# A change to a kernel

A Trainium2 kernel in raw Bass. Each change is traced through the code before it is run; then its result is given, and at the end why.

## The inputs

From the reference program:

~~~python
kernel_name = 'mk_vit_tower_cls_d1_tok_img4096_r4_869221'
~~~

The reference program's inputs, by name, type and shape:

~~~text
x: float32 [32, 128, 64, 2]
cls_tok: float32 [1, 1, 1024]
L0_tok_log_dt: float32 [128]
L0_tok_B: float32 [128, 64, 2]
L0_tok_inv_A_real: float32 [128, 64]
L0_tok_A_imag: float32 [128, 64]
L0_attn_Wq: float32 [1024, 1024]
L0_attn_Wk: float32 [256, 1024]
L0_attn_Wv: float32 [256, 1024]
L0_attn_Wo: float32 [1024, 1024]
L0_ffn_w: float32 [1024, 1024]
L0_ffn_b: float32 [1024]
~~~

## The kernel

This version passes the check below. Parts that the changes do not touch are left out, as marked.

~~~python
from contextlib import ExitStack
from dataclasses import dataclass
import math
from typing import Any
import numpy as np
import concourse.bass as bass
from concourse import mybir
F32 = mybir.dt.float32
F32R = mybir.dt.float32r
BF16 = mybir.dt.bfloat16
I32 = mybir.dt.int32
ALU = mybir.AluOpType
ACT = mybir.ActivationFunctionType
AX = mybir.AxisListType
P = 128
NB = 32
NH = 128
NS = 64
L = 1024
JB = 8
PB = L // JB
HEADS, HKV, DH = 32, 8, 32
GQ = HEADS // HKV
HALVES = HEADS // 16
EC = L // P
KV = HKV * DH
QKV = L + 2 * KV
NBLK = QKV // 512
# ... lines 29 to 34 left out
NCP = NH // CP
# ... lines 36 to 71 left out
def shifted(tile, k):
    m, p = tile
    q = p + k
    return m + q // 2, q % 2
def number(tile):
    return 2 * tile[0] + tile[1]
def nth(tile):
    return number(tile) + 1
def fixed(tile):
    return isinstance(tile[0], int)
def at(tile, n):
    return fixed(tile) and number(tile) == n
def exists(tile, count):
    return not fixed(tile) or 0 <= number(tile) < count
def has_rows(tile):
    return not fixed(tile) or -1 <= number(tile) < NB
def last_rows(tile):
    return at(tile, -1)
def at_least(eng, sem, value):
    if isinstance(value, int) and value <= 0:
        return
    eng.wait_ge(sem, value)
def columns(shape, dtype):
    return int(np.prod(shape)) * mybir.dt.size(dtype) // 4
ARENA = 52016
W_BLOCK = 2 * EC * BK
MIX = (
# ... lines 99 to 111 left out
MIX_LOOP = (("yb", 8192, (2, CP, PB), F32), ("ho", 44096, (2, CH, 2 * PB), F32), ("cls_sb", 48192, (L,), F32))
WEIGHTS = tuple((f"w_{part}{b}", W_BLOCK * b + EC * BK * i, (EC, BK), F32R)
                for b in range(NBLK) for i, part in enumerate(("hi", "lo")))
RAW = (("raw2", 31808, (4, L), F32), ("raw1", 35904, (4, L), F32), ("raw0", 40000, (4, L), F32))
W_PREP = (("w_raw", 36928, (4, L), F32), ("wq", 50496, (2, L), BF16))
ATTENTION = (
    ("xT_hi", 24576, (2, EC, P + 2), F32R), ("xT_lo", 26656, (2, EC, P + 2), F32R),
    ("hbuf", 28736, (2, L), F32), ("xn", 30784, (L,), F32), ("sm", 31808, (2, GQ, P), F32),
    ("qT", 32832, (HALVES, GQ, P), F32), ("kT", 33856, (2, HALVES, P), F32), ("v_sb", 34368, (2, KV), F32),
# ... lines 121 to 127 stand in the diff
    ("ya", 6144, (2, L), F32), ("wo_hi", 8192, (EC, L), F32R), ("wo_lo", 16384, (EC, L), F32R),
    ("cT_hi", 24576, (2, EC, P), F32R), ("cT_lo", 26624, (2, EC, P), F32R), ("ctx_in", 28736, (2, L), F32),
    ("h_in0", 30784, (L,), F32), ("bias_sb", 32832, (L,), F32),
# ... lines 131 to 135 left out
def overlaid(nc, ctx, *layouts):
    tensors = {}
    for i, layout in enumerate(layouts):
        with ExitStack() as placed:
            end = 0
            for name, first, shape, dtype in layout:
                assert first >= end and first % 8 == 0, name
                if first > end:
                    placed.enter_context(nc.sbuf_tensor(f"gap{i}_{end}", [P, first - end], F32))
# ... lines 145 to 147 left out
    ctx.enter_context(nc.sbuf_tensor("arena", [P, ARENA], F32))
    return tensors
def overlaid_banks(nc, ctx, *layouts):
# ... lines 151 to 155 left out
    ctx.enter_context(nc.psum_tensor("banks", [P, 8, BK], F32))
# ... lines 157 to 177 left out
def mix_stage(nc, ctx, x, log_dt, B, inv_A, A_im, consts, h_dram, sbuf, psum, cst, ident_b, half_c, less_magic,
# ... lines 179 to 181 left out
    def sem(name):
        return ctx.enter_context(nc.semaphore("mix_" + name))
# ... lines 184 to 194 left out
    ps = [psum[f"mix_ps{i}"] for i in range(OUT_BANKS)]
    g_ps = psum["mix_g"]
    ident = cst[:, C_ID:C_ID + P]
# ... lines 198 to 209 left out
    turned = sem("turned")
# ... lines 211 to 226 left out
    def sync(sp, load_cls, load_last_rows):
        sp.dma_start(o["x"][:, 0:NS], inv_A).then_inc(in_loaded, 16)
        sp.dma_start(o["x"][:, NS:NS + 1], log_dt.rearrange("(h a) -> h a", a=1)).then_inc(in_loaded, 16)
        sp.dma_start(aim[:], A_im).then_inc(in_loaded, 16)
        sp.dma_start(cst[:], consts[:, 0:C_KEEP]).then_inc(cst_loaded, 16)
        sp.dma_start(cst_mix[:], consts[:, C_KEEP:C_ALL]).then_inc(cst_loaded, 16)
        for r in range(XR):
            sp.dma_start(xin[:, 4 * r:4 * r + 4], x[4 * r:4 * r + 4].rearrange("c h n r -> h c n r")
                         ).then_inc(x_loaded[r], 16)
        sp.dma_start(bin_[:], B).then_inc(b_loaded, 16)
        load_next(sp)
        for k in range(NCP):
            for half in range(2):
                if (k, half) == (0, 1):
                    sp.wait_ge(products, 1)
                    load_cls(sp)
                sp.wait_ge(rows_out, unit(k, half, PAIRS))
                if (k, half) == (NCP - 1, 1):
                    load_last_rows(sp, ho[:, half, CH - 1, :], range(0, 2))
                for j in range(JB // 2):
                    h0 = k * CP + half * CH
                    sp.dma_start(h_dram[0:NB, h0:h0 + CH, 2 * j * PB:2 * (j + 1) * PB],
                                 ho[NB * j:NB * j + NB, half, :, :]).then_inc(rows_stored[half], 16)
# ... lines 250 to 278 left out
        for r, (kind, i) in enumerate(TURNS):
# ... lines 280 to 387 left out
    def vector(v):
# ... lines 389 to 393 left out
        V = nc.vector
# ... lines 395 to 498 left out
        for k in range(1, NCP):
            coefficients(k, 0)
            powers(k)
            if k + 1 < NCP:
# ... lines 503 to 511 stand in the diff
    TAIL = (-1, 1)
    def sem(name):
        return ctx.enter_context(nc.semaphore("att_" + name))
# ... lines 515 to 517 left out
    ident = cst[:, C_ID:C_ID + P]
    cls_sb, w_raw, wq, wq8 = sbuf["cls_sb"], sbuf["w_raw"], sbuf["wq"], sbuf["wq8"]
    xT_hi, xT_lo, hbuf, xn, sm = sbuf["xT_hi"], sbuf["xT_lo"], sbuf["hbuf"], sbuf["xn"], sbuf["sm"]
# ... lines 521 to 530 stand in the diff
    h_end_in = sem("h_end_in")
    v0_out = shared["v0_out"]
# ... lines 533 to 537 left out
    turned = sem("turned")
    hi_done = sem("hi_done")
    lo_done = sem("lo_done")
    ROUNDS = [("w", i) for i in range(EC)] + [("x", i) for i in range(XROUNDS)] + \
             [("w", i) for i in range(EC, NBLK * EC)]
    R_MIX, R_ALL = EC, len(ROUNDS)
# ... lines 544 to 549 left out
    quantised = sem("quantised")
    w_turned = sem("w_turned")
    w_stored = sem("w_stored")
    scales_out = shared["scales_out"]
# ... lines 554 to 556 left out
    rstd_ready = sem("rstd_ready")
    xn_ready = sem("xn_ready")
    x_turned = sem("x_turned")
    x_hi = sem("x_hi")
    x_lo = sem("x_lo")
    projected = sem("projected")
    v_stored = shared["v_stored"]
    rot_ready = sem("rot_ready")
    rope_ready = shared["rope_ready"]
# ... lines 566 to 568 left out
    q_stored = sem("q_stored")
    scored = sem("scored")
    masked = shared["masked"]
    negmax_ready = sem("negmax_ready")
    exp_done = sem("exp_done")
# ... lines 574 to 582 stand in the diff
    rest_out = shared["rest_out"]
    def group_at(t, s, lag):
        return (shifted(t, -1), s - lag) if s >= lag else (shifted(t, -2), s - lag + STEPS)
    def rounds_at(t, s):
        if at(t, -2):
            return {0: range(8, 12), 2: range(12, 14), 5: range(14, 16), 7: range(16, 18)}.get(s, ())
        if at(t, -1) and s < 4:
# ... lines 590 to 596 stand in the diff
        if at(t, -1):
            return {5: 0}.get(s)
# ... lines 599 to 612 left out
        return ()
    def wo_rounds_at(t, s):
# ... lines 615 to 621 stand in the diff
        body((0, 0))
        body((0, 1))
# ... lines 624 to 632 left out
    def load_cls(sp):
        sp.dma_start(cls_sb[:], cls.rearrange("a b e -> (a b) e").to_broadcast([P, L])).then_inc(cls_in, 16)
    def load_last_rows(eng, rows, parts):
        eng.wait_ge(rows_out, 8 * NCP)
# ... lines 637 to 648 stand in the diff
                         .rearrange("a t e -> (a t) e"), ctxo[:, half, :]).then_inc(ctx_stored[half], 16)
        def store_ml(b):
            sp.wait_ge(exp_done, STEPS * number(b) + STEPS)
            sp.dma_start(ml_dram[bass.ds(number(b), 1)], ml[P - 1:P, b[1]].rearrange("p s h -> p (s h)")
                         ).then_inc(ml_stored[b[1]], 16)
        def load_w_pair(i):
            if i < 2:
                sp.wait_ge(turned, R_RAW1)
# ... lines 657 to 665 stand in the diff
                sp.dma_start(h_dram[NB, NB:P], cls.rearrange("a b e -> (a b) e").to_broadcast([P - NB, L])
                             ).then_inc(rest_out, 16)
                sp.dma_start(h_dram[NB, 0:NB], h_dram[0:NB, P - 1, :]).then_inc(rest_out, 16)
# ... lines 669 to 690 stand in the diff
            sp.wait_ge(h_stored[half], 16 * JB // 2 * NCP)
        iterations(sp, body)
    def gpsimd(pool):
        G = nc.gpsimd
# ... lines 695 to 697 left out
        def rope_sum(t, blk):
            cols = KV if blk == 0 else BK
            rows = slice(0, NB if last_rows(t) else P)
# ... lines 701 to 703 left out
            elif blk == 0:
                at_least(pool, k_turned, number(t))
                dst = rsk[:]
            else:
# ... lines 708 to 713 stand in the diff
            G.tensor_tensor(pr[:, g % 4], pr[:, g % 4], ri[:, g % 2, :].unsqueeze(2).to_broadcast([P, GQ, P]),
                            ALU.mult).then_inc(p_ready, 1)
        def save_ctx(b, half):
            pool.wait_ge(ctx_ready, 2 * number(b) + half + 1)
            G.tensor_copy(c_end[:, GQ * half:GQ * half + GQ, bass.ds(number(b), 1)],
                          ctxo[:, half, :].rearrange("p (q k) -> p q k", q=GQ)[:, :, P - 1:P]
                          ).then_inc(ctx_saved, 1)
        def body(t):
# ... lines 722 to 729 stand in the diff
                if s == 1 and has_rows(b):
# ... lines 731 to 744 stand in the diff
    def pe_round(pe, r):
        kind, i = ROUNDS[r]
        if r == 0:
            pe.wait_ge(products, 2 * NCP)
# ... lines 749 to 757 left out
        bank = ps[r % 4 + (4 if r < R_MIX else 0)]
# ... lines 759 to 763 left out
    def tensor(pe, turn_wo, project_first):
        PARTS = ((xT_hi, w_hi), (xT_hi, w_lo), (xT_lo, w_hi))
        def project(t, n0, n1):
            for n in range(n0, n1):
# ... lines 768 to 785 left out
                mm = nc.tensor.matmul(bank[:], x_part[:, t[1], e, tok:tok + P], w_part[blk][:, e, :],
                                      start=(r == 0), stop=(r == EC * 3 - 1))
                if r == EC * 3 - 1:
                    mm.then_inc(projected, 1)
        def turn_k(t):
# ... lines 791 to 797 stand in the diff
            mm.then_inc(k_turned, 1)
# ... lines 799 to 805 stand in the diff
                    pe.wait_ge(x_lo, 2 * nth(b) + 4)
            else:
                pe.wait_ge(q_stored, 2 * u + 1)
            for q in range(GQ):
                mm = nc.tensor.transpose(Y_BANK[:, q * P:(q + 1) * P], rsq[:, q * P:(q + 1) * P], ident)
            mm.then_inc(q_turned, 1)
# ... lines 812 to 818 stand in the diff
                                         xn[:, (4 * r + q) * P:(4 * r + q + 1) * P], ident)
            mm.then_inc(x_turned, 1)
        def turn_w(u):
            pe.wait_ge(quantised, u + 1)
# ... lines 823 to 831 left out
            for i in range(EC):
                mm = nc.tensor.transpose(bank[:, i * P:(i + 1) * P], wq[:, u % 2, i * P:(i + 1) * P], ident_b[:])
            mm.then_inc(w_turned, 1)
        def scores(b, half):
            at_least(pe, masked, STEPS * number(b) + 4 * half)
            pe.wait_ge(q_stored, 2 * number(b) + half + 1)
            pe.wait_ge(k_stored, number(b) + 1)
            if at(b, 0) and half == 0:
                pe.wait_ge(w_stored, 6)
            for q in range(GQ):
                for j in range(4):
                    rows = slice(DH * j, DH * (j + 1))
# ... lines 844 to 900 stand in the diff
                    turn_w(u)
                if has_rows(t):
# ... lines 903 to 911 left out
    def act_round(act, r):
        kind, i = ROUNDS[r]
# ... lines 914 to 916 left out
        bank = ps[r % 4 + (4 if r < R_MIX else 0)]
        if kind == "x":
            nc.scalar.copy(xT_hi[:, :, 4 * i:4 * i + 4, 0],
                           bank[:].rearrange("p (c k) -> p c k", c=4)[:, :, 0].unsqueeze(1)
# ... lines 921 to 927 stand in the diff
                           ).then_inc(k_stored, 1)
        def store_q(t, half):
            act.wait_ge(q_turned, 2 * number(t) + half + 1)
            nc.scalar.copy(qT[:, half], Y_BANK[:].rearrange("p (q k) -> p q k", q=GQ)).then_inc(q_stored, 1)
# ... lines 932 to 939 left out
            a.then_inc(exp_done, 1)
        def split_x(n, r):
# ... lines 942 to 959 stand in the diff
            nc.scalar.activation(wq[:, u % 2, :], w_raw[:, u % 4, :], ACT.Identity, bias=less_magic[:]
                                 ).then_inc(quantised, 1)
# ... lines 962 to 965 left out
        def body(t):
            b, c, n = shifted(t, -1), shifted(t, -2), shifted(t, 1)
            for s in range(STEPS):
# ... lines 969 to 994 stand in the diff
                    store_w(u)
                for u in w_quantise_at(t, s):
# ... lines 997 to 1001 left out
    def vector(v, lower_wo, split_first):
        V = nc.vector
        def lower_round(r):
            kind, i = ROUNDS[r]
# ... lines 1006 to 1015 left out
        def statistics(n):
# ... lines 1017 to 1021 left out
            rows = slice(0, NB if last_rows(n) else P)
            for q in range(2):
                V.bn_stats(st[rows, q, :], hbuf[rows, n[1], q * BK:(q + 1) * BK]).then_inc(stats, 1)
            v.wait_ge(stats, 2 * u + 2)
            V.memset(gate[:], 0.0)
# ... lines 1027 to 1039 stand in the diff
            v.wait_ge(x_hi, 2 * nth(n) + r + 1)
            V.tensor_tensor(xT_lo[:, n[1], 4 * r:4 * r + 4, 1:WHOLE],
# ... lines 1042 to 1044 left out
        def rotate(t, blk):
# ... lines 1046 to 1048 left out
            rows = slice(0, P)
            if last_rows(t):
                cos, sin = (C_EK, C_EK + DH) if blk == 0 else (C_EQ, C_EQ + DH)
                rows = slice(0, NB)
            count = rows.stop
            bank = PROJ[(t[1] + blk) % 2][rows, 0:heads * DH].rearrange("p (h d) -> p h d", d=DH)
# ... lines 1055 to 1061 left out
            V.tensor_tensor(b[:, :, 0:hd], bank[:, :, hd:DH],
                            cst[rows, sin:sin + hd].unsqueeze(1).to_broadcast([count, heads, hd]), ALU.mult)
# ... lines 1064 to 1078 stand in the diff
            at_least(v, exp_done, n - 1)
            V.tensor_tensor(sm[:, g % 2], S_BANK[g % 4][:].rearrange("p (q k) -> p q k", q=GQ),
                            cst[:, C_MASK:C_MASK + P].unsqueeze(1).to_broadcast([P, GQ, P]),
# ... lines 1082 to 1107 left out
        def body(t):
            b, n = shifted(t, -1), shifted(t, 1)
            for s in range(STEPS):
# ... lines 1111 to 1116 stand in the diff
                if exists(d, NB):
                    mask(d, g)
# ... lines 1119 to 1122 left out
                    lower_round(r)
                if s == 1 and has_rows(n):
# ... lines 1125 to 1134 stand in the diff
                if i is not None:
                    round_w(i)
# ... lines 1137 to 1168 left out
def ffn_stage(nc, ctx, bias, h_dram, ctx_dram, tail_dram, v0_dram, scale_dram, ml_dram, out, sbuf, psum, cst, ident_b, half_c,
# ... lines 1170 to 1173 left out
    def sem(name):
        return ctx.enter_context(nc.semaphore("ffn_" + name))
    wo_raw, wo_hi, wo_lo, wq8 = sbuf["wo_raw"], sbuf["wo_hi"], sbuf["wo_lo"], sbuf["wq8"]
    w_scale, bias_sb, ctx_in = sbuf["w_scale"], sbuf["bias_sb"], sbuf["ctx_in"]
    h_in = [sbuf["h_in0"], sbuf["h_in1"]]
    cT_hi, cT_lo, h1, hb, xn, xr = sbuf["cT_hi"], sbuf["cT_lo"], sbuf["h1"], sbuf["hb"], sbuf["f_xn"], sbuf["xr"]
    ya, yo, xq, xqT = sbuf["ya"], sbuf["yo"], sbuf["xq"], sbuf["xqT"]
    prod, ctx_end, c_end = sbuf["prod"], sbuf["ctx_end"], sbuf["c_end"]
    q_end, k_end, v_end = sbuf["q_end"], sbuf["k_end"], sbuf["v_end"]
    ml_end, s_end, nm_end, e_end, w_end = sbuf["ml_end"], sbuf["s_end"], sbuf["nm_end"], sbuf["e_end"], sbuf["w_end"]
    st, mv, ve, rstd, gate, xm, xs, xi = small_sb
    ident = cst[:, C_ID:C_ID + P]
    C_BANK = [psum["ffn_c0"], psum["ffn_c1"]]
    Y_BANK = [psum["ffn_y0"], psum["ffn_y1"]]
    O_BANK = [psum["ffn_o0"], psum["ffn_o1"]]
# ... lines 1189 to 1195 left out
    h_loaded = [sem(f"h_loaded{i}") for i in range(2)]
# ... lines 1197 to 1205 left out
    rstd_ready = sem("rstd_ready")
# ... lines 1207 to 1219 left out
    c_end_turned = sem("c_end_turned")
    end_link = sem("end_link")
# ... lines 1222 to 1228 stand in the diff
    def last_rows(t):
        return at(t, NB)
# ... lines 1231 to 1244 left out
    def load_ctx(sp, n):
        if not fixed(n) or number(n) >= 2:
            sp.wait_ge(c_lo, 2 * number(n) - 2)
        if not last_rows(n):
            for half in range(2):
                sp.wait_ge(ctx_stored[half], 16 * (number(n) + 1))
        src = tail_dram if last_rows(n) else ctx_dram[bass.ds(number(n), 1)].rearrange("a t e -> (a t) e")
        sp.dma_start(ctx_in[:, n[1], :], src).then_inc(ctx_loaded[n[1]], 16)
    def load_h(sp, n):
        if not fixed(n) or number(n) >= 2:
            sp.wait_ge(resid, 2 * number(n) - 2)
        sp.dma_start(h_in[n[1]][:], h_dram[bass.ds(number(n), 1)].rearrange("a t e -> (a t) e")
                     ).then_inc(h_loaded[n[1]], 16)
# ... lines 1258 to 1266 stand in the diff
        sp.dma_start(w_scale[:], scale_dram.to_broadcast([P, L])).then_inc(scales_in, 16)
        sp.wait_ge(scored, 2 * NB)
        sp.dma_start(bias_sb[:], bias.rearrange("(a o) -> a o", a=1).to_broadcast([P, L])).then_inc(bias_in, 16)
    def sync(sp):
        def store(c):
            sp.wait_ge(out_ready, number(c) + 1)
            if last_rows(c):
                for p in range(2):
                    sp.wait_ge(out_stored[p], 16 * NB // 2)
                sp.dma_start(out[:, P, :], yo[0:NB, c[1], :]).then_inc(out_stored[c[1]], 16)
                sp.dma_start(out[:, 0, :], yo[NB:2 * NB, c[1], :]).then_inc(out_stored[c[1]], 16)
            else:
                sp.dma_start(out[bass.ds(number(c), 1), 1:P + 1, :].rearrange("a t e -> (a t) e"),
                             yo[:, c[1], :]).then_inc(out_stored[c[1]], 16)
        def body(t):
            if exists(shifted(t, 2), NT):
                load_ctx(sp, shifted(t, 2))
            if exists(shifted(t, 1), NT) and not at(t, 0):
                load_h(sp, shifted(t, 1))
            if exists(shifted(t, -2), NT):
                store(shifted(t, -2))
            if at(t, 2):
                sp.wait_ge(v0_out, 16)
                for q in range(GQ):
                    sp.dma_start(tail_dram[NB:P].rearrange("t (g q d) -> t g q d", g=HKV, q=GQ)[:, :, q, :],
                                 v0_dram.rearrange("o (g d) -> o g d", g=HKV).to_broadcast([P - NB, HKV, DH])
                                 ).then_inc(rest_out, 16)
            if at(t, 3):
# ... lines 1295 to 1300 stand in the diff
        iterations(sp, body)
        for p in range(2):
            sp.wait_ge(out_stored[p], 16 * ((NT + 1 - p) // 2 + (p == NB % 2)))
# ... lines 1304 to 1384 left out
    def tensor(pe):
# ... lines 1386 to 1412 left out
        def body(t):
# ... lines 1414 to 1425 left out
            if exists(c, NT):
                dense_layer(c, 0)
# ... lines 1428 to 1434 stand in the diff
        def body(t):
            c, n = shifted(t, -1), shifted(t, 1)
            if exists(n, NT) and not last_rows(n):
                upper_ctx(act, n)
            if exists(c, NT):
                act.wait_ge(xq_turned, number(c) + 1)
                nc.scalar.copy(xqT[:, c[1], :, :].rearrange("p c k -> p (c k)"), psb[:]).then_inc(xq_stored, 1)
            if last_rows(n):
                upper_ctx(act, n)
            if at(t, 1):
                act.wait_ge(end_args, 1)
                nc.scalar.activation(e_end[0:NB], w_end[0:NB], ACT.Exp).then_inc(end_exp, 1)
        iterations(act, body)
    def vector(v):
        V = nc.vector
# ... lines 1450 to 1561 left out
    return Engines(sync, gpsimd, tensor, scalar, vector), load_first, load_scales, turn_wo, project_first, copy_wo, lower_wo, \
        upper_first, lower_first
# ... lines 1564 to 1569 stand in the diff
    scale_dram = nc.dram_tensor("w_scales", (1, L), F32, kind="Internal").ap()
    with ExitStack() as ctx:
        sbuf = overlaid(nc, ctx, MIX, MIX_LOOP, WEIGHTS, RAW, W_PREP, ATTENTION, WO_RAW, FFN)
        psum = overlaid_banks(
# ... lines 1574 to 1578 left out
        def sb(name, shape, dt=F32):
            return ctx.enter_context(nc.sbuf_tensor(name, [P] + list(shape), dt))
        def sem(name):
            return ctx.enter_context(nc.semaphore(name))
        cst = sb("cst", (C_KEEP,))
        ident_b = sb("ident_b", (P,), BF16)
        half_c = sb("half_c", (1,))
        less_magic = sb("less_magic", (1,))
        att_small = (sb("ml", (2, 2, HEADS)), sb("ri", (2, GQ)), sb("st", (2, 6)), sb("mv", (2,)), sb("ve", (1,)),
                     sb("rstd", (1,)), sb("gate", (1,)), sb("wmax", (EC,)), sb("wsc", (EC,)), sb("winv", (EC,)))
        ffn_small = (sb("ffn_st", (2, 6)), sb("ffn_mv", (2,)), sb("ffn_ve", (1,)), sb("ffn_rstd", (1,)),
                     sb("ffn_gate", (1,)), sb("xm", (1,)), sb("xs", (2, 1)), sb("xi", (1,)))
        raw_in = [sem(f"raw_in{i}") for i in range(NBLK)]
        wo_in = [sem(f"wo_in{i}") for i in range(2)]
        h_stored = [sem(f"h_stored{i}") for i in range(2)]
# ... lines 1594 to 1602 stand in the diff
            sp.dma_start(raw0[:, 0:2, :], Wk.rearrange("(t p) e -> p t e", p=P)).then_inc(raw_in[0], 16)
            sp.dma_start(raw0[:, 2:4, :], Wv.rearrange("(t p) e -> p t e", p=P)).then_inc(raw_in[0], 16)
# ... lines 1605 to 1609 left out
        def load_wo(sp):
            for b in range(2):
                sp.dma_start(sbuf["wo_raw"][:, 4 * b:4 * b + 4, :],
                             Wo[b * BK:(b + 1) * BK, :].rearrange("(t p) f -> p t f", p=P)).then_inc(wo_in[b], 16)
        def load_w(sp, rows, i):
            return sp.dma_start(rows, w[2 * i * P:2 * (i + 1) * P, :].rearrange("(t p) i -> p t i", p=P))
# ... lines 1616 to 1623 stand in the diff
        with nc.Block() as block:
# ... lines 1625 to 1631 stand in the diff
                mix.gpsimd(pool)
                att.gpsimd(pool)
                ffn.gpsimd(pool)
            @block.tensor
            def _(pe):
                mix.tensor(pe, lambda i: turn_first(pe, i))
                att.tensor(pe, turn_wo, project_first)
                ffn.tensor(pe)
# ... lines 1640 to 1646 stand in the diff
                mix.vector(v)
                att.vector(v, lower_wo, lower_first)
# ... lines 1649 to 1665 left out
~~~

## The check

Each version is built for the chip and then run in the instruction-level simulator with its race detector on. The run must end, and the outputs must be finite and agree with the reference within bounds. A version can fail by a data race, a semaphore race, a deadlock, NaN or inf, wrong values, a read of memory that it has not written, or a refusal by the build. The simulator fills memory that was never written with NaN and refuses most reads of bytes that still belong to an earlier tile. The race detector takes semaphore waits and drains, with what follows from them, as order. Queue order serves between TensorE's matmuls and transposes, except in the row-tile case below; on another engine it does not order a compute instruction's write after an earlier compute instruction's read, whatever the distance. It also counts as data races, when nothing orders them, two engines on one PSUM bank and 32-partition quadrant, reads included; two matmuls from different row tiles of one tiling mode into one bank and quadrant; and two Pool instructions in which different Q7 cores both read or both write the same 16 partitions, the cores being counted from each operand's start partition. A wait on an engine's compute instruction covers its earlier compute instructions. Most reads of SBUF or PSUM bytes last written under another tensor's name are refused, padding included.

## Change 1, to the kernel above

~~~diff
--- before.py
+++ after.py
@@ -121,7 +121,8 @@
     ("pr", 34880, (4, GQ, P), F32), ("pT", 36928, (HALVES, 4, GQ * P), F32), ("ctxo", 41024, (HALVES, GQ * P), F32),
     ("ra", 42048, (BK,), F32), ("rb", 42560, (BK,), F32), ("rsq", 43072, (BK,), F32), ("rsk", 43584, (KV,), F32),
     ("c_end", 43840, (EC, P), F32), ("q_end", 44864, (L,), F32), ("k_end", 45888, (KV,), F32),
-    ("v_end", 46144, (KV,), F32), ("wq8", 46400, (EC, L), BF16))
+    ("v_end", 46144, (KV,), F32), ("wq8", 46400, (EC, L), BF16),
+    ("pB", 50496, (2, 4, GQ, DH), F32), ("v_new", 51520, (KV,), F32))
 WO_RAW = (("wo_raw", 0, (EC, L), F32),)
 FFN = (
     ("h1", 0, (2, L), F32), ("hb", 2048, (2, L), F32), ("f_xn", 4096, (L,), F32), ("xr", 5120, (L,), F32),
@@ -503,9 +504,8 @@
                 whole(k + 1)
             coefficients(k, 1)
     return Engines(sync, gpsimd, tensor, scalar, vector)
-def attention_stage(nc, ctx, cls, h_dram, ctx_dram, tail_dram, ml_dram, v0_dram, scale_dram, sbuf, psum, small_sb, cst,
-                    ident_b, half_c, less_magic, h_stored, products, rows_out, powers_ready, raw_in, load_wo,
-                    load_w, shared):
+def attention_stage(nc, ctx, cls, h_dram, p_dram, ctx_dram, tail_dram, ml_dram, v0_dram, scale_dram, sbuf, psum, small_sb, cst,
+                    ident_b, half_c, less_magic, h_stored, products, rows_out, powers_ready, raw_in, load_w, shared):
     XROUNDS = EC * P // BK
     STEPS = HKV
     WHOLE = P + 1
@@ -521,10 +521,11 @@
     qT, kT, v_sb, pr, pT, ctxo = sbuf["qT"], sbuf["kT"], sbuf["v_sb"], sbuf["pr"], sbuf["pT"], sbuf["ctxo"]
     ra, rb, rsq, rsk, c_end = sbuf["ra"], sbuf["rb"], sbuf["rsq"], sbuf["rsk"], sbuf["c_end"]
     q_end, k_end, v_end = sbuf["q_end"], sbuf["k_end"], sbuf["v_end"]
+    pB, v_new = sbuf["pB"], sbuf["v_new"]
     ml, ri, st, mv, ve, rstd, gate, wmax, wsc, winv = small_sb
     ps = [psum[f"att_ps{i}"] for i in range(8)]
     S_BANK = ps[0:4]
-    PT_BANK = ps[4]
+    C_BANK = ps[4]
     Y_BANK = ps[5]
     PROJ = [ps[6], ps[7]]
     h_loaded = [sem(f"h_loaded{i}") for i in range(2)]
@@ -574,9 +575,13 @@
     inverse_ready = sem("inverse_ready")
     p_ready = sem("p_ready")
     p_turned = shared["p_turned"]
-    p_stored = shared["p_stored"]
+    p_parted = shared["p_parted"]
+    p_whole = [sem(f"p_whole{i}") for i in range(HALVES)]
+    no_keys = sem("no_keys")
+    c_end_zero = sem("c_end_zero")
+    v_moved = sem("v_moved")
     weighed = shared["weighed"]
-    ctx_ready = sem("ctx_ready")
+    ctx_ready = shared["ctx_ready"]
     ctx_saved = shared["ctx_saved"]
     ctx_stored = shared["ctx_stored"]
     ml_stored = shared["ml_stored"]
@@ -590,7 +595,7 @@
             return range(18 + 2 * s, 20 + 2 * s)
         return ()
     def x_bank(n, r):
-        return PT_BANK if r == 1 and fixed(n) and nth(n) <= 2 else Y_BANK
+        return C_BANK if r == 1 and fixed(n) and nth(n) <= 2 else Y_BANK
     def heads_of(g):
         return slice(16 * (g // 4) + g % 4, 16 * (g // 4) + 16, 4)
     def w_round_at(t, s):
@@ -615,7 +620,7 @@
         n = STEPS if at(t, NB + 1) else 0
         return (2 * (s + n) - 2, 2 * (s + n) - 1) if at(t, NB) and s > 0 or at(t, NB + 1) and s == 0 else None
     def w_bank(u):
-        return S_BANK[u % 4] if u < 6 else PT_BANK
+        return S_BANK[u % 4] if u < 6 else C_BANK
     def iterations(eng, body):
         body((-1, 0))
         body((-1, 1))
@@ -637,12 +642,12 @@
         for j in parts:
             cols = L // GQ
             eng.dma_start(hbuf[0:NB, 1, j * cols:(j + 1) * cols], rows[NB * j:NB * j + NB]).then_inc(h_end_in, 16)
-    def sync(sp, load_first, load_scales):
-        def load(t):
-            if not at(t, 0):
-                sp.wait_ge(xn_ready, nth(t) - 1)
-            sp.dma_start(hbuf[:, t[1], :], h_dram[bass.ds(number(t), 1)].rearrange("a t e -> (a t) e")
-                         ).then_inc(h_loaded[t[1]], 16)
+    def load(eng, t):
+        if not at(t, 0):
+            eng.wait_ge(xn_ready, nth(t) - 1)
+        eng.dma_start(hbuf[:, t[1], :], h_dram[bass.ds(number(t), 1)].rearrange("a t e -> (a t) e")
+                      ).then_inc(h_loaded[t[1]], 16)
+    def sync(sp, load_scales):
         def store(b, half):
             sp.wait_ge(ctx_ready, 2 * number(b) + half + 1)
             sp.dma_start(ctx_dram[bass.ds(number(b), 1), :, half * BK:(half + 1) * BK]
@@ -657,9 +662,29 @@
             else:
                 sp.wait_ge(quantised, 2 * i - 2)
             load_w(sp, w_raw[:, 2 * (i % 2):2 * (i % 2) + 2, :], i).then_inc(w_in[i % 2], 16)
+        def no_later_keys():
+            sp.wait_ge(c_end_zero, 1)
+            for k, q in ((2, 0), (3, 0), (3, 1)):
+                sp.dma_start(p_dram[:, DH * k:DH * (k + 1), q, :].rearrange("g k f -> k g f"),
+                             c_end[DH * k:DH * (k + 1)]).then_inc(no_keys, 16)
+        def part_p(b, g):
+            sp.wait_ge(p_turned, STEPS * number(b) + g + 1)
+            for q in range(4):
+                keys = min(q + 2, 4)
+                sp.dma_start(p_dram[g].rearrange("(k d) q f -> q d k f", k=4)[q, :, 0:keys],
+                             pB[DH * q:DH * (q + 1), g % 2, 0:keys].rearrange("d k h f -> d k (h f)")
+                             ).then_inc(p_parted[g % 2], 16)
+        def whole_p(b, g):
+            if at(b, 0) and g == 0:
+                sp.wait_ge(quantised, EC)
+                sp.wait_ge(no_keys, 48)
+            sp.wait_ge(p_parted[g % 2], 256 * number(b) + 64 * (g // 2) + 64)
+            sp.dma_start(pT[:, g // 4, g % 4, :], p_dram[g].rearrange("k q f -> k (q f)")
+                         ).then_inc(p_whole[g // 4], 16)
         def body(t):
-            if exists(shifted(t, 2), NB):
-                load(shifted(t, 2))
+            c = shifted(t, -2)
+            if exists(shifted(t, 2), NB) and fixed(t) and number(t) <= 0:
+                load(sp, shifted(t, 2))
             if at(t, -2):
                 load_w_pair(0)
                 load_w_pair(1)
@@ -669,22 +694,27 @@
             if at(t, 0):
                 load_w_pair(2)
                 load_w_pair(3)
+                no_later_keys()
             if at(t, 1):
-                sp.wait_ge(v_stored, nth((0, 0)) + 1)
+                sp.wait_ge(v_moved, 1)
                 sp.dma_start(v0_dram, v_sb[0:1, 0, :]).then_inc(v0_out, 16)
             if at(t, 2):
                 sp.wait_ge(w_scaled, EC // 2)
                 with nc.allow_non_contiguous_dma(reason="1024 scales"):
                     sp.dma_start(scale_dram.rearrange("a (t p) -> (a p) t", p=P), wsc[:]).then_inc(scales_out, 16)
-            if at(t, NB - 1):
-                sp.wait_ge(projected, NBLK * nth(t) + 1)
-                load_wo(sp)
-            if at(t, NB):
-                load_first(sp)
-            if exists(shifted(t, -2), NB):
-                store_ml(shifted(t, -2))
-                store(shifted(t, -2), 0)
-                store(shifted(t, -2), 1)
+            for s in range(STEPS):
+                if s == 4 and exists(c, NB):
+                    store(c, 0)
+                d, g = group_at(t, s, 4)
+                if exists(d, NB):
+                    part_p(d, g)
+                d, g = group_at(t, s, 5)
+                if exists(d, NB):
+                    whole_p(d, g)
+                if s == 1 and exists(c, NB):
+                    store_ml(c)
+                if s == 7 and exists(c, NB):
+                    store(c, 1)
             if at(t, NB):
                 load_scales(sp)
         for half in range(2):
@@ -708,6 +738,11 @@
                 at_least(pool, q_turned, 2 * number(t) + blk - 1)
                 dst = rsq[:]
             G.tensor_tensor(dst, ra[rows, 0:cols], rb[rows, 0:cols], ALU.add).then_inc(rope_ready, 1)
+        def normalise(n):
+            G.tensor_scalar(xn[:], hbuf[:, n[1], :], mv[:, 0:1], rstd[:], ALU.subtract, ALU.mult
+                            ).then_inc(xn_ready, 1)
+        def move_v(t):
+            G.tensor_copy(v_sb[:, t[1], :], v_new[:]).then_inc(v_moved, 1)
         def normalise_p(b, g):
             n = STEPS * number(b) + g
             pool.wait_ge(inverse_ready, n + 1)
@@ -722,8 +757,16 @@
             b, c, n = shifted(t, -1), shifted(t, -2), shifted(t, 1)
             if at(t, -1):
                 pool.wait_ge(xn_ready, 1)
-                G.memset(c_end[:], 0.0)
+                G.memset(c_end[:], 0.0).then_inc(c_end_zero, 1)
             for s in range(STEPS):
+                if s == 2 and exists(b, NB):
+                    pool.wait_ge(v_stored, nth(b) + 1)
+                    if not fixed(b) or number(b) >= 2:
+                        pool.wait_ge(weighed, 2 * (number(b) - 1))
+                        pool.wait_ge(v0_out, 16)
+                if s == 3 and has_rows(n) and not last_rows(n):
+                    pool.wait_ge(rstd_ready, nth(n) + 1)
+                    pool.wait_ge(x_turned, 2 * nth(n))
                 d, g = group_at(t, s, 3)
                 if exists(d, NB):
                     normalise_p(d, g)
@@ -731,14 +774,18 @@
                     rope_sum(b, 2)
                 if s == 2 and has_rows(n):
                     inverse_deviation(n)
-                if s == 3 and exists(c, NB):
-                    save_ctx(c, 0)
+                if s == 2 and exists(b, NB):
+                    move_v(b)
+                if s == 3 and has_rows(n) and not last_rows(n):
+                    normalise(n)
                 if s == 4 and has_rows(t):
                     rope_sum(t, 0)
-                if s == 5 and exists(c, NB):
-                    save_ctx(c, 1)
+                if s == 4 and exists(c, NB):
+                    save_ctx(c, 0)
                 if s == 7 and has_rows(t):
                     rope_sum(t, 1)
+                if s == 7 and exists(c, NB):
+                    save_ctx(c, 1)
         pool.wait_ge(cls_var_ready, 1)
         G.tensor_tensor(rstd[:], ve[:], half_c[:], ALU.pow).then_inc(cls_rstd_ready, 1)
         iterations(pool, body)
@@ -791,7 +838,6 @@
             u = number(t)
             pe.wait_ge(rope_ready, NBLK * nth(t) + 1)
             at_least(pe, q_stored, 2 * u)
-            at_least(pe, ctx_ready, 2 * u - 2)
             pe.wait_ge(x_lo, 2 * nth(t) + 2)
             for a in range(HALVES):
                 mm = nc.tensor.transpose(Y_BANK[:, a * P:(a + 1) * P], rsk[:, a * P:(a + 1) * P], ident)
@@ -799,7 +845,6 @@
         def turn_q(b, half):
             u = number(b)
             pe.wait_ge(rope_ready, NBLK * nth(b) + 2 + half)
-            at_least(pe, ctx_ready, 2 * u - 2 + half)
             if half == 0:
                 pe.wait_ge(k_stored, u + 1)
                 if exists(shifted(b, 1), NB):
@@ -812,7 +857,6 @@
         def turn_x(n, r):
             pe.wait_ge(xn_ready, nth(n) + 1)
             at_least(pe, x_lo, 2 * nth(n) + (r if x_bank(n, r) is Y_BANK else 0))
-            at_least(pe, ctx_ready, 2 * number(n) - 4)
             at_least(pe, k_stored, number(n))
             for q in range(4):
                 mm = nc.tensor.transpose(x_bank(n, r)[:, q * P:(q + 1) * P],
@@ -844,57 +888,44 @@
                     mm = nc.tensor.matmul(S_BANK[j][:, q * P:(q + 1) * P], qT[rows, half, q, :],
                                           kT[rows, b[1], half, :], start=True, stop=True)
             mm.then_inc(scored, 1)
-        def turn_p(b, g):
-            n = STEPS * number(b) + g
-            pe.wait_ge(p_ready, n + 1)
-            at_least(pe, p_stored, n)
-            if at(b, 0) and g == 0:
-                pe.wait_ge(w_stored, EC)
-            for q in range(GQ):
-                mm = nc.tensor.transpose(PT_BANK[:, q * P:(q + 1) * P], pr[:, g % 4, q, :], ident)
-            mm.then_inc(p_turned, 1)
         def weigh(b, half):
             u = number(b)
-            pe.wait_ge(p_stored, STEPS * u + 4 * half + 4)
-            pe.wait_ge(v_stored, nth(b) + 1)
+            if at(b, 0) and half == 0:
+                pe.wait_ge(w_stored, EC)
+            pe.wait_ge(p_whole[half], 64 * (u + 1))
+            pe.wait_ge(v_moved, u + 1)
             at_least(pe, ctx_ready, 2 * u + half)
-            if exists(shifted(b, 1), NB):
-                pe.wait_ge(q_stored, 2 * u + 3 + half)
-            else:
-                pe.wait_ge(q_stored, 2 * u + 2)
             for j in range(4):
                 g = 4 * half + j
                 for q in range(GQ):
-                    mm = nc.tensor.matmul(Y_BANK[DH * q:DH * (q + 1), j * P:(j + 1) * P],
+                    mm = nc.tensor.matmul(C_BANK[DH * q:DH * (q + 1), j * P:(j + 1) * P],
                                           v_sb[:, b[1], g * DH:(g + 1) * DH],
-                                          pT[:, half, j, q * P:(q + 1) * P], start=True, stop=True)
+                                          pT[:, half, j, :].rearrange("p (a h f) -> p h a f", a=4, h=GQ)[:, q],
+                                          start=True, stop=True)
             mm.then_inc(weighed, 1)
         def body(t):
             b, c, n = shifted(t, -1), shifted(t, -2), shifted(t, 1)
             per_step = NBLK * EC * 3 // STEPS
             ahead = 4
             for s in range(STEPS):
+                if s % 4 == 1 and exists(b, NB):
+                    scores(b, s // 4)
+                if s == 5 and exists(t, NB):
+                    turn_k(t)
                 if has_rows(t):
                     project(t, s * per_step, s * per_step + ahead)
-                if s % 4 == 1 and exists(b, NB):
-                    scores(b, s // 4)
-                d, g = group_at(t, s, 4)
-                if exists(d, NB):
-                    turn_p(d, g)
                 if s == 0 and exists(b, NB):
                     turn_q(b, 0)
-                if s == 2 and exists(c, NB):
-                    weigh(c, 0)
                 if s == 3 and exists(b, NB):
                     turn_q(b, 1)
-                if s == 4 and exists(c, NB):
-                    weigh(c, 1)
-                if s == 5 and exists(t, NB):
-                    turn_k(t)
+                if s == 3 and exists(c, NB):
+                    weigh(c, 0)
                 if s == 6 and has_rows(n):
                     turn_x(n, 0)
                 if s == 7 and has_rows(n):
                     turn_x(n, 1)
+                if s == 7 and exists(c, NB):
+                    weigh(c, 1)
                 for r in rounds_at(t, s):
                     pe_round(pe, r)
                 for u in w_turns_at(t, s):
@@ -921,7 +952,7 @@
                            .to_broadcast([P, 2, 4])).then_inc(hi_done, 1)
         else:
             nc.scalar.copy(w_hi[i // EC][:, i % EC, :], bank[:]).then_inc(hi_done, 1)
-    def scalar(act, copy_wo, split_first):
+    def scalar(act, copy_wo, split_first, load_wo, load_first):
         def store_k(t):
             act.wait_ge(k_turned, number(t) + 1)
             nc.scalar.copy(kT[:, t[1]], Y_BANK[:, 0:HALVES * P].rearrange("p (a k) -> p a k", a=HALVES)
@@ -942,18 +973,22 @@
             act.wait_ge(x_turned, 2 * nth(n) + r + 1)
             nc.scalar.copy(xT_hi[:, n[1], 4 * r:4 * r + 4, 1:WHOLE],
                            x_bank(n, r)[:].rearrange("p (c k) -> p c k", c=4)).then_inc(x_hi, 1)
-        def store_p(b, g):
-            if at(b, 0) and g == 0:
-                act.wait_ge(quantised, EC)
-            act.wait_ge(p_turned, STEPS * number(b) + g + 1)
-            at_least(act, weighed, 2 * number(b) + g // 4 - 1)
-            nc.scalar.copy(pT[:, g // 4, g % 4, :], PT_BANK[:]).then_inc(p_stored, 1)
+        def store_v(t):
+            bank = PROJ[t[1]]
+            act.wait_ge(projected, NBLK * nth(t) + 1)
+            if last_rows(t):
+                for half in range(2):
+                    act.wait_ge(h_stored[half], 16 * JB // 2 * NCP)
+                nc.scalar.copy(v_end[0:NB], bank[0:NB, KV:2 * KV]).then_inc(v_stored, 1)
+                return
+            at_least(act, v_moved, number(t))
+            nc.scalar.copy(v_new[:], bank[:, KV:2 * KV]).then_inc(v_stored, 1)
         def context(b, half):
             u = 2 * number(b) + half
             act.wait_ge(weighed, u + 1)
             at_least(act, ctx_stored[half], 16 * number(b))
             at_least(act, ctx_saved, u - 1)
-            nc.scalar.copy(ctxo[:, half, :], Y_BANK[:]).then_inc(ctx_ready, 1)
+            nc.scalar.copy(ctxo[:, half, :], C_BANK[:]).then_inc(ctx_ready, 1)
         def quantise_w(u):
             act.wait_ge(w_rounded, u + 1)
             at_least(act, w_turned, u - 1)
@@ -969,26 +1004,31 @@
                 if wo_rounds_at(t, s):
                     copy_wo(act, wo_rounds_at(t, s)[0])
                     copy_wo(act, wo_rounds_at(t, s)[1])
-                d, g = group_at(t, s, 4)
-                if exists(d, NB):
-                    store_p(d, g)
+                if s == 0 and exists(shifted(t, 2), NB) and not (fixed(t) and number(t) <= 0):
+                    load(act, shifted(t, 2))
                 if s == 0 and exists(b, NB):
                     store_q(b, 0)
                 if s == 0 and at(t, NB):
                     act.wait_ge(projected, NBLK * (NB + 1))
+                    load_first(act)
                     split_first(act)
-                if s == 2 and exists(c, NB):
-                    context(c, 0)
                 if s == 3 and exists(b, NB):
                     store_q(b, 1)
-                if s == 4 and exists(c, NB):
-                    context(c, 1)
+                if s == 3 and exists(c, NB):
+                    context(c, 0)
+                if s == 3 and at(t, NB - 1):
+                    act.wait_ge(projected, NBLK * nth(t) + 1)
+                    load_wo(act)
+                if s == 4 and has_rows(t):
+                    store_v(t)
                 if s == 5 and exists(t, NB):
                     store_k(t)
                 if s == 6 and has_rows(n):
                     split_x(n, 0)
                 if s == 7 and has_rows(n):
                     split_x(n, 1)
+                if s == 7 and exists(c, NB):
+                    context(c, 1)
                 for r in rounds_at(t, s):
                     act_round(act, r)
                 for u in w_turns_at(t, s):
@@ -1027,13 +1067,10 @@
             V.bn_aggr(mv[rows], st[rows].rearrange("p a b -> p (a b)")).then_inc(aggr, 1)
             v.wait_ge(aggr, u + 1)
             V.tensor_scalar(ve[rows], mv[rows, 1:2], 1e-5, None, ALU.add).then_inc(var_ready, 1)
-        def normalise(n):
-            u = nth(n)
-            v.wait_ge(rstd_ready, u + 1)
-            at_least(v, x_turned, 2 * u)
-            if last_rows(n):
-                v.wait_ge(turned, R_MIX + XROUNDS)
-            rows = slice(0, NB if last_rows(n) else P)
+        def normalise_last_rows(n):
+            v.wait_ge(rstd_ready, 1)
+            v.wait_ge(turned, R_MIX + XROUNDS)
+            rows = slice(0, NB)
             V.tensor_scalar(xn[rows], hbuf[rows, n[1], :], mv[rows, 0:1], rstd[rows], ALU.subtract, ALU.mult
                             ).then_inc(xn_ready, 1)
         def split_x(n, r):
@@ -1064,15 +1101,14 @@
             V.tensor_tensor(b[:, :, hd:DH], bank[:, :, 0:hd],
                             cst[rows, sin + hd:sin + DH].unsqueeze(1).to_broadcast([count, heads, hd]),
                             ALU.mult).then_inc(rot_ready, 1)
-        def store_v(t):
-            bank = PROJ[t[1]]
-            if last_rows(t):
-                V.tensor_copy(v_end[0:NB], bank[0:NB, KV:2 * KV]).then_inc(v_stored, 1)
-                return
-            if not fixed(t) or number(t) >= 2:
-                v.wait_ge(weighed, 2 * (number(t) - 1))
-                v.wait_ge(v0_out, 16)
-            V.tensor_copy(v_sb[:, t[1], :], bank[:, KV:2 * KV]).then_inc(v_stored, 1)
+        def part_turned(b, g):
+            n = STEPS * number(b) + g
+            v.wait_ge(p_ready, n + 1)
+            at_least(v, p_parted[g % 2], 256 * number(b) + 64 * (g // 2))
+            if at(b, 0) and g == 0:
+                v.wait_ge(w_turned, EC)
+            V.transpose(pB[:, g % 2].rearrange("p k h f -> p h k f"),
+                        pr[:, g % 4].rearrange("p h (k f) -> p h k f", k=4)).then_inc(p_turned, 1)
         def mask(b, g):
             n = STEPS * number(b) + g
             v.wait_ge(scored, 2 * number(b) + g // 4 + 1)
@@ -1111,6 +1147,9 @@
                 d, g = group_at(t, s, 3)
                 if exists(d, NB):
                     inverse(d, g)
+                d, g = group_at(t, s, 4)
+                if exists(d, NB):
+                    part_turned(d, g)
                 if s == 7 and has_rows(n):
                     split_x(n, 0)
                 d, g = group_at(t, s, 1)
@@ -1125,10 +1164,8 @@
                     statistics(n)
                 if s == 3 and has_rows(t):
                     rotate(t, 0)
-                if s == 4 and has_rows(t):
-                    store_v(t)
-                if s == 4 and has_rows(n):
-                    normalise(n)
+                if s == 4 and last_rows(n):
+                    normalise_last_rows(n)
                 if s == 6 and has_rows(t):
                     rotate(t, 1)
                 i = w_round_at(t, s)
@@ -1222,7 +1259,8 @@
     end_args = sem("end_args")
     end_exp = sem("end_exp")
     end_ready = sem("end_ready")
-    weighed, masked, p_stored, p_turned = shared["weighed"], shared["masked"], shared["p_stored"], shared["p_turned"]
+    weighed, masked, p_parted, p_turned = shared["weighed"], shared["masked"], shared["p_parted"], shared["p_turned"]
+    ctx_ready = shared["ctx_ready"]
     ctx_stored, ctx_saved, ml_stored = shared["ctx_stored"], shared["ctx_saved"], shared["ml_stored"]
     rest_out, scales_out, v_stored = shared["rest_out"], shared["scales_out"], shared["v_stored"]
     v0_out = shared["v0_out"]
@@ -1258,9 +1296,9 @@
     def load_first(sp):
         sp.wait_ge(xn_ready, NB + 1)
         sp.wait_ge(x_turned, 2 * NB + 2)
-        for t in ((0, 0), (0, 1)):
-            load_ctx(sp, t)
-            load_h(sp, t)
+        load_ctx(sp, (0, 0))
+        load_h(sp, (0, 0))
+        load_ctx(sp, (0, 1))
     def load_scales(sp):
         sp.wait_ge(rope_ready, NBLK * (NB + 1))
         sp.wait_ge(scales_out, 16)
@@ -1295,6 +1333,9 @@
                 sp.wait_ge(end_ready, 1)
                 sp.dma_start(tail_dram[0:NB], ctx_end[0:NB]).then_inc(rest_out, 16)
                 sp.wait_ge(rest_out, 16 * (3 + GQ))
+        for i in range(2):
+            sp.wait_ge(p_parted[i], 256 * NB)
+        load_h(sp, (0, 1))
         for i in range(2):
             sp.wait_ge(ml_stored[i], 16 * NB // 2)
         sp.dma_start(ml_end[0:NB].rearrange("p s h -> p (s h)"), ml_dram).then_inc(ml_in, 16)
@@ -1428,7 +1469,7 @@
                 dense_layer(c, 1)
             if at(t, 2):
                 turn_c_end()
-        pe.wait_ge(p_stored, 8 * NB)
+        pe.wait_ge(ctx_ready, 2 * NB)
         pe.wait_ge(masked, 8 * NB)
         iterations(pe, body)
     def scalar(act):
@@ -1564,6 +1605,7 @@
 def program(nc, x, cls_tok, log_dt, B, inv_A, A_im, Wq, Wk, Wv, Wo, w, bias, consts, out):
     h_dram = nc.dram_tensor("h_rows", (NB + 1, P, L), F32, kind="Internal").ap()
     ctx_dram = nc.dram_tensor("ctx_turned", (NB, P, L), F32, kind="Internal").ap()
+    p_dram = nc.dram_tensor("p_blocks", (HKV, P, 4, P), F32, kind="Internal").ap()
     tail_dram = nc.dram_tensor("ctx_last_rows", (P, L), F32, kind="Internal").ap()
     ml_dram = nc.dram_tensor("softmax_last_rows", (NB, 2 * HEADS), F32, kind="Internal").ap()
     v0_dram = nc.dram_tensor("cls_value", (1, KV), F32, kind="Internal").ap()
@@ -1594,9 +1636,10 @@
         products = sem("mix_products")
         rows_out = sem("mix_rows_out")
         powers_ready = sem("mix_powers_ready")
-        shared = {name: sem(name) for name in ("v_stored", "rope_ready", "masked", "p_turned", "p_stored", "weighed",
-                                               "ctx_saved", "rest_out", "scales_out", "v0_out")}
+        shared = {name: sem(name) for name in ("v_stored", "rope_ready", "masked", "p_turned", "weighed",
+                                               "ctx_ready", "ctx_saved", "rest_out", "scales_out", "v0_out")}
         shared["ctx_stored"] = [sem(f"ctx_stored{i}") for i in range(2)]
+        shared["p_parted"] = [sem(f"p_parted{i}") for i in range(2)]
         shared["ml_stored"] = [sem(f"ml_stored{i}") for i in range(2)]
         def load_qkv(sp):
             raw0 = sbuf["raw0"]
@@ -1616,8 +1659,8 @@
         mix = mix_stage(nc, ctx, x, log_dt, B, inv_A, A_im, consts, h_dram, sbuf, psum, cst, ident_b, half_c, less_magic,
                         h_stored, products, rows_out, powers_ready, load_qkv)
         att, turn_first, copy_first, load_cls, load_last_rows, x_turned, scored, rope_ready, xn_ready = attention_stage(
-            nc, ctx, cls_tok, h_dram, ctx_dram, tail_dram, ml_dram, v0_dram, scale_dram, sbuf, psum, att_small, cst,
-            ident_b, half_c, less_magic, h_stored, products, rows_out, powers_ready, raw_in, load_wo, load_w, shared)
+            nc, ctx, cls_tok, h_dram, p_dram, ctx_dram, tail_dram, ml_dram, v0_dram, scale_dram, sbuf, psum, att_small, cst,
+            ident_b, half_c, less_magic, h_stored, products, rows_out, powers_ready, raw_in, load_w, shared)
         ffn, load_first, load_scales, turn_wo, project_first, copy_wo, lower_wo, upper_first, lower_first = ffn_stage(
             nc, ctx, bias, h_dram, ctx_dram, tail_dram, v0_dram, scale_dram, ml_dram, out, sbuf, psum, cst, ident_b, half_c,
             ffn_small, wo_in, shared, x_turned, scored, rope_ready, xn_ready)
@@ -1625,7 +1668,7 @@
             @block.sync
             def _(sp):
                 mix.sync(sp, load_cls, load_last_rows)
-                att.sync(sp, load_first, load_scales)
+                att.sync(sp, load_scales)
                 ffn.sync(sp)
             @block.gpsimd
             def _(pool):
@@ -1640,7 +1683,7 @@
             @block.scalar
             def _(act):
                 mix.scalar(act, lambda i: copy_first(act, i), load_last_rows)
-                att.scalar(act, copy_wo, upper_first)
+                att.scalar(act, copy_wo, upper_first, load_wo, load_first)
                 ffn.scalar(act)
             @block.vector
             def _(v):
~~~

### Trace

1. Hunks in order.
- Layout: adds `pB` (50496, 1024 words) and `v_new` (51520, 256 words).
- Signatures: `p_dram` in, `load_wo` out of `attention_stage`.
- Banks: `PT_BANK` becomes `C_BANK` (ps[4]). Semaphores: `p_parted[2]`, `p_whole[2]`, `no_keys`, `c_end_zero`, `v_moved`; `p_stored` goes.
- SP: `part_p`, `whole_p`, `no_later_keys`; stores spread over the steps; `load` is shared with ACT.
- Pool: `normalise`, `move_v`, later `save_ctx`.
- PE: `turn_p` removed; `weigh` writes `C_BANK`; some `ctx_ready` waits removed.
- ACT: `store_p` removed; `store_v`, `load`, `load_wo`, `load_first` added.
- Vector: `normalise` kept only for the last rows; `store_v` removed; `part_turned` added.
- FFN: `load_h(sp, (0, 1))` deferred behind `p_parted`; PE waits `ctx_ready`.

2. Space. `pB` ends at 50496 + 1024 = 51520; `v_new` ends at 51776, below ARENA = 52016. `pB` covers exactly `wq`. `part_turned` waits `w_turned, EC` at (0,0), so PE has finished reading `wq`. Closed.

3. Do the values survive the block transpose? The Trainium skill (VectorE) says that the DVE transposes 32×32 blocks, not a full 128×128. So `pB[32q+d, k, h, f] = pr[32q+f, h, 32k+d]`. `part_p` puts that at `p_dram[g][32k+d, q, 32h+f]`, and `whole_p` gives `pT` a free order (q, h, f). `weigh` reads "p (a h f) -> p h a f" at head q, giving 4×32 = 128 query columns in token order. The blocks skipped by `keys = min(q + 2, 4)` are (2,0), (3,0) and (3,1), the three that `no_later_keys` zeroes. Each zero DMA is [32, 8, 128] on both sides. `whole_p` waits `no_keys, 48`. Closed.

4. Counts. Each group adds 4 × 16 = 64 to `p_parted[g % 2]`, 256 per tile. For b=0, g=2: the vector waits 64 and `whole_p` waits 128. For b=31, g=7: `whole_p` waits 256·31 + 192 + 64 = 8192 = 256·NB. `part_p(g+2)` is issued after the wait of `whole_p(g)`, so no later increment can meet it. `p_whole` gets 64 per half and tile, matching `64 * (u + 1)`.

5. Is `pT` or `p_dram` overwritten early? `whole_p(b,0)` is at s=5 of t=b+1. SP has passed `store(b-1, 0)` at s=4, which waits `ctx_ready`, hence `weigh(b-1,0)`. `whole_p(b,4)` is at s=1 of t=b+2, after `store(b-1,1)` at s=7. `part_p(b+1,0)` at s=4 of t=b+2 follows `store(b,0)` in the same step, and `part_p(b+1,4)` follows `store(b,1)`. Both stores imply that the `p_whole` reads landed. Closed.

6. `normalise` on Pool. Are `mv` and `rstd` overwritten while it reads them? `statistics(n+1)` runs at s=1 of the next iteration. Before it, at s=7, the vector runs `split_x(n, 0)`, waiting `x_hi`, which follows `x_turned` and so `xn_ready` of n. Pool's next `rstd` write follows that through the variance of n+1. `xn_ready` has two producers, but Pool waits `xn_ready, 1` at t=-1 before its first increment. Closed.

7. Y bank without the `ctx_ready` waits: `weigh` has left it, and `turn_k`, `turn_q` and `turn_x` chain through `q_stored`, `k_stored` and `x_lo`. In `C_BANK`, tile 1's second x turn is drained before `weigh(0,0)`, since `turn_q(0,0)` waits `x_lo` 2·1+4 = 6. Closed.

8. `v_new`/`v_sb`: ACT waits `v_moved, number(t)` before refilling `v_new`. `move_v(b)` waits `v_stored, nth(b)+1` and, from tile 2, `weighed, 2(b-1)` and `v0_out`. For b=2 that is `weighed` 2, tile 0. Data order holds.

9. Which PSUM bank does `store_v` read, and who else reads it? `bank = PROJ[t[1]]`, columns KV:2KV, now on ACT. `rotate(t, 0)` on the vector engine reads `PROJ[(t[1] + blk) % 2]` with blk=0, the same bank, columns 0:KV. Before the change both ran on the vector engine. Now they are two engines on the same bank and quadrants. The Trainium skill (PSUM) says ScalarE read with VectorE read on one bank × quadrant collides, disjoint columns included; the check counts reads too.

10. Is there an order? `store_v` waits `projected, NBLK * nth(t) + 1`, then `h_stored` for the last rows or `v_moved, number(t)` otherwise. `projected` is the event that makes the bank readable for both engines. None of these follows `rotate(t, 0)`: `h_stored` comes from the mix stage's stores and `v_moved` concerns earlier tiles. No `rot_ready` or `rope_ready` wait was added.

11. Can an unseen wait in `rotate` hold it behind `store_v(t)`? Its opening lines are left out but unchanged. In the old code `rotate(t,0)` at s=3 preceded `store_v(t)` at s=4 on the same queue, so a wait there for this tile's `v_stored` would have hung the passing version.

12. Can an earlier ACT wait imply the rotation? At t=(-1,1), before s=4, ACT has only x and w rounds (s<4), following `turned`. The printed vector order puts `lower_round` before the s=3 `rotate`, so those rounds do not need the rotation. There are no scores or exps yet, and w rounding at t=-1 starts at s=5. PE's third block, which reuses the bank, starts at n=48, s=5. `store_k`, which would follow the rotation through `rope_ready`, is at s=5, after `store_v`. So rows 0:32 of PROJ[1] are read by VectorE and ScalarE unordered at t=-1. At t=0 the printed `store_v` waits supply no order either.

13. Remaining places. `load_wo` on ACT keeps its `projected` wait. `load_h(0,1)` waits both `p_parted` totals. SP's `v_moved` wait at t=1 needs only Pool's s=2, which does not need SP's later steps. Other FFN overlays are left out.

14. Weighing. The transpose route, its counts and its buffer reuse hold. The fault met first is the V copy moved to ACT: with no wait between `store_v` and `rotate(t, 0)`, both read one PSUM bank and quadrant from t=-1 onward. The forecast is a race report on a PROJ bank.

Verdict before the run: it fails with a data race (chance of passing: 10 in 100).

### Result

The version failed with a data race.

~~~text
PsumBankConflict: PSUM bank conflict (core 0): DVE READ(att_ps7) and the earlier Activation READ(att_ps7) both use PSUM bank 7, partitions 0-31, and nothing orders them: the earlier instruction is Activation instruction #258 and engine DVE is only synchronized with Activation instructions through #257.
Prior Instruction I-5555 : ACT TensorCopy wait:S[h_stored1]>=512 out=[dt.float32@v_end_set:[[256, 32], [1, 256]]] in=[dt.float32@att_ps7_set+256:[[512, 32], [1, 256]]]  update:S[v_stored]++1
Current Instruction I-6775 : DVE TensorTensor wait:S[att_projected]>=1 out=[dt.float32@ra_set:[[512, 32], [1, 256]]] in=[dt.float32@att_ps7_set:[[512, 32], [1, 256]], dt.float32@cst_set+448:[[512, 32], [0, 8], [1, 32]]] op=AluOpType.mult 
~~~

## Trying a fix

Steps 9 to 12 found this. The Activation read is `store_v`'s copy into `v_end`, columns 256 on; the DVE read is `rotate(t, 0)` writing `ra`. Both use `att_ps7`, bank 7, partitions 0-31, at t=(-1,1), and `projected` orders neither against the other.

~~~diff
--- before.py
+++ after.py
@@ -977,4 +977,5 @@
             bank = PROJ[t[1]]
             act.wait_ge(projected, NBLK * nth(t) + 1)
+            act.wait_ge(rot_ready, NBLK * nth(t) + 1)
             if last_rows(t):
                 for half in range(2):
~~~

`rotate` ends each block with one `rot_ready` increment, so `NBLK * nth(t) + 1` covers block 0 and its earlier reads, for the last rows and every whole tile. Vector rotates at s=3 and ACT copies at s=4, so no cycle shows. The count likely holds, as `turn_k` uses the same one on `rope_ready`. Left-out overlays of `v_new` or `pB`, or a bank-reuse wait in `project`, could still hide a second fault. Chance of passing: 77 in 100.

The patched version passed the check.

The run confirms the order: the patched version passed the check, though it was not run on a chip. The patch cures the fault. Its wait gives up the overlap of the value copy with block 0's rotation on that bank, which the change had opened, and leaves the copy on ACT. The kept `projected` wait adds no order, since the rotation itself waits for it. The printed code shows no second place to mend. The waits in `project` before block 2 reuses the bank are left out, so that the later copy stays safe from that write rests on the passing run. The pass bears out the forecast's count on `rot_ready`.

## Why change 1 failed

The deciding rule, in the check's text and in the Trainium skill's PSUM page, is that two engines on one bank and quadrant collide when nothing orders their accesses and they overlap, reads included, even at disjoint columns. The check reports the missing order itself. In the original kernel both reads were on the vector engine, so these two could not collide.

On a chip. Results would be harmed when the reads overlap: the PSUM page measured ScalarE-read against VectorE-read raising `PSUM_COLLISION`, mostly with wrong data. This kernel was not run on one.

The trace in hindsight. Steps 9 and 10 decided it, and step 12 placed it at t = -1, rows 0:32 of `PROJ[1]`.

Step 12 is inexact in "ACT has only x and w rounds (s<4)": `range(18 + 2 * s, 20 + 2 * s)` gives rounds 18 to 25, all of kind w, because the two x rounds are 8 and 9, taken at t = -2. The same step places `store_k` at s=5, but `exists(t, NB)` keeps it from running at t = -1 at all. The conclusion stands.

The counts recompute: 256·31 + 192 + 64 = 8192 in step 4, and `x_lo` 6 in step 7.

Step 11 had to argue around the left-out opening of `rotate`; the result settles that no wait there orders the reads. The transpose, `p_parted`, `pT` and `normalise` steps are supported in the simulator by the patched version, which keeps that code. No second fault showed.

To carry over. When a PSUM read moves to another engine, check whether any other engine, its old one included, still reads or writes that bank and quadrant, even in other columns. A shared wait on the producing matmul does not order the two readers; one must follow the other's completion, by a direct wait or through a chain of waits, or the two must use different banks or quadrants.
